# A change to a kernel

A Trainium2 kernel in Tile for eight cores. Each change is traced through the code before it is run; then its result is given, and at the end why.

## The inputs

From the reference program:

~~~python
kernel_name = 'mk_adaln_d1_jaxref_r4_b2df3d'
~~~

The reference program's inputs, by name, type and shape, before any split over the cores:

~~~text
L0_attn_x: bfloat16 [2, 2048, 256]
L0_attn_Wq: bfloat16 [256, 256]
L0_attn_bq: bfloat16 [256]
L0_attn_Aq: bfloat16 [8, 256]
L0_attn_Bq: bfloat16 [256, 8]
L0_attn_Wk: bfloat16 [256, 256]
L0_attn_bk: bfloat16 [256]
L0_attn_Ak: bfloat16 [8, 256]
L0_attn_Bk: bfloat16 [256, 8]
L0_attn_Wv: bfloat16 [256, 256]
L0_attn_bv: bfloat16 [256]
L0_attn_Av: bfloat16 [8, 256]
L0_attn_Bv: bfloat16 [256, 8]
L0_attn_Wo: bfloat16 [256, 256]
L0_attn_bo: bfloat16 [256]
L0_attn_Ao: bfloat16 [8, 256]
L0_attn_Bo: bfloat16 [256, 8]
L0_ffn_gate_w: bfloat16 [8, 256]
L0_ffn_shared_gate: bfloat16 [512, 256]
L0_ffn_shared_up: bfloat16 [512, 256]
L0_ffn_shared_down: bfloat16 [256, 512]
L0_ffn_r_gate: bfloat16 [8, 512, 256]
L0_ffn_r_up: bfloat16 [8, 512, 256]
L0_ffn_r_down: bfloat16 [8, 256, 512]
L0_c: bfloat16 [2, 256]
L0_wmod: bfloat16 [256, 1536]
~~~

## The kernel

This version passes the check below. Parts that the changes do not touch are left out, as marked.

~~~python
import numpy as np
import concourse.bass as bass
import concourse.tile as tile
from concourse import mybir
dt = mybir.dt
AF = mybir.ActivationFunctionType
OP = mybir.AluOpType
F32, F16, BF, I32 = dt.float32, dt.float16, dt.bfloat16, dt.int32
KAPPA = 3.6
EPS = 1e-5
SQRT_MAGIC = 532487669.0
NQ = 128
NB = 3
# ... lines 14 to 26 left out
def kernel(tc: tile.TileContext, ins: dict, outs: list) -> None:
    nc = tc.nc
    P = "L0_attn_"
    x_d = ins[P + "x"]
    out_d = outs[0]
    PS = bass.MemoryType.PSUM
    ET = mybir.EngineType
    with (
        nc.allow_low_precision(reason="16-bit operands of matmuls"),
        tc.manual_schedule(),
        tc.tile_pool(name="sb", bufs=1) as sb,
        tc.tile_pool(name="pp", bufs=4) as pp,
        tc.tile_pool(name="psS", bufs=2, space=PS) as psS,
        tc.tile_pool(name="psA", bufs=1, space=PS) as psA,
        tc.tile_pool(name="psM", bufs=1, space=PS) as psM,
# ... lines 42 to 61 stand in the diff
        for n in ("bq", "bv"):
            rows[n] = pro.tile([1, 16, 32], BF, name="row" + n)
            nc.vector.memset(rows[n][:], 0.0)
        def load_row(n):
            nc.gpsimd.dma_start(rows[n][:, :, 0:16], ins[P + n][:].rearrange("(o h d) -> o h d", o=1, d=16))
# ... lines 67 to 99 stand in the diff
        wgT = sb.tile([128, 2, 4608], BF, name="wgT")
        wuT = sb.tile([128, 2, 4608], BF, name="wuT")
        wdT = sb.tile([128, 4, 2304], BF, name="wdT")
        for dst, rn, sn in ((wgT, "r_gate", "shared_gate"), (wuT, "r_up", "shared_up")):
            nc.sync.dma_start_transpose(dst[:, :, 4096:4608], ins["L0_ffn_" + sn][:, :])
            nc.sync.dma_start_transpose(dst[:, :, 0:4096], ins["L0_ffn_" + rn][:, :, :].rearrange("e f h -> (e f) h"))
        nc.sync.dma_start_transpose(wdT[:, :, 2048:2304], ins["L0_ffn_shared_down"][:, :])
        nc.sync.dma_start_transpose(wdT[:, :, 0:2048], ins["L0_ffn_r_down"][:, :, :].rearrange("e h f -> (e h) f"))
        wkT = pro.tile([128, 2, 16, 32], F16, name="wkT")
        wqT = pro.tile([128, 2, 16, 32], F16, name="wqT")
        wks = pro.tile([128, 2, 16, 32], F16, name="wks")
        for t in (wkT, wqT, wks):
            nc.vector.memset(t[:], 0.0)
        ones = sb.tile([128, 128], BF, name="ones")
        nc.vector.memset(ones[:], 1.0)
        V = [sb.tile([128, 4, 16, 32], BF, name=f"V{j}") for j in range(4)]
# ... lines 116 to 122 stand in the diff
        nc.vector.tensor_copy(id16[:], idb)
        sgn = sb.tile([128, 2], F32, name="sgn")
        nc.vector.tensor_copy(sgn[:], tab[:, 512:514])
        kone, qneg = sgn[:, 0:1], sgn[:, 1:2]
        selF = sb.tile([128, 128], F32, name="selF")
        th = pro.tile([128, 2], F32, name="th")
        sc2 = pro.tile([128, 2], F16, name="sc2")
        sa = sb.tile([128, 2], F32, name="sa")
        ca1 = sb.tile([128, 2], F32, name="ca1")
        ca2 = sb.tile([128, 2], F32, name="ca2")
        def mod_cols(mp, ms):
            for k, m in enumerate(ms):
                for h in range(2):
                    for t in range(2):
                        nc.tensor.matmul(
                            mp[:, 2 * k + h : 2 * k + h + 1],
                            wmod[:, t, 256 * m + 128 * h : 256 * m + 128 * h + 128],
                            sc2[:, t : t + 1],
                            start=(t == 0),
# ... lines 142 to 159 stand in the diff
        rs = pro.tile([128, 16], F32, name="rs")
        nm = pro.tile([128, 16], F32, name="nm")
        z = pro.tile([128, 16, 256], F16, name="z")
        hT = [pro.tile([128, 2, 512], F16, name=f"hT{j}") for j in range(4)]
        def stats(t):
            nc.vector.bn_stats(st[:, t, :], X[t // 4][:, t % 4, :])
            nc.vector.bn_aggr(mv[:, t, :], st[:, t, :])
        def rstd(t0, t1):
            nc.gpsimd.tensor_scalar(out=rs[:, t0:t1], in0=mv[:, t0:t1, 1], scalar1=EPS, scalar2=None, op0=OP.add)
            nc.gpsimd.tensor_tensor(out=rs[:, t0:t1], in0=rs[:, t0:t1], in1=mhalf[:, 0 : t1 - t0], op=OP.pow)
            nc.gpsimd.tensor_scalar(out=nm[:, t0:t1], in0=mv[:, t0:t1, 0], scalar1=-1.0, scalar2=None, op0=OP.mult)
            nc.gpsimd.tensor_mul(nm[:, t0:t1], nm[:, t0:t1], rs[:, t0:t1])
        def norm(t, eng):
            xt = X[t // 4][:, t % 4, :]
            if eng == "act":
                nc.scalar.activation(z[:, t, :], xt, AF.Identity, scale=rs[:, t : t + 1], bias=nm[:, t : t + 1])
            else:
                nc.gpsimd.tensor_scalar(
                    out=z[:, t, :], in0=xt, scalar1=rs[:, t : t + 1], scalar2=nm[:, t : t + 1], op0=OP.mult, op1=OP.add
                )
        def flip(t, tp):
            for cc in range(2):
                nc.tensor.transpose(tp[:, cc, 128 * (t % 4) : 128 * (t % 4) + 128], z[:, t, 128 * cc : 128 * cc + 128], id16[:])
        def modulate(j, tp, a, b, act):
            for cc in range(2):
                if act:
                    nc.scalar.activation(hT[j][:, cc, a:b], tp[:, cc, a:b], AF.Identity, scale=ca1[:, cc : cc + 1], bias=sa[:, cc : cc + 1])
                else:
                    nc.vector.tensor_scalar(
                        out=hT[j][:, cc, a:b], in0=tp[:, cc, a:b], scalar1=ca1[:, cc : cc + 1], scalar2=sa[:, cc : cc + 1], op0=OP.mult, op1=OP.add
# ... lines 190 to 334 stand in the diff
        xr = sb.tile([128, 4, 256], F32, name="xr")
        gwT = sb.tile([128, 2, 8], BF, name="gwT")
        sbm = sb.tile([128, 2], F32, name="sbm")
        cb1 = sb.tile([128, 2], F32, name="cb1")
        iota = sb.tile([128, 8], F32, name="iota")
# ... lines 340 to 430 stand in the diff
                if wide:
                    n = int(np.prod(shape[1:]))
                    esz = 2 if dtype in (F16, BF) else 4
                    t = psS.tile([128, NB * 2048 // esz], dtype, name=name, tag="S")
                    ap = t[0 : shape[0], 0:n]
                    if len(shape) == 3:
                        ap = ap.rearrange("p (a b) -> p a b", a=shape[1])
                    return ap
# ... lines 439 to 458 stand in the diff
                nc.tensor.transpose(tp2[:, cc, :], z2[:, 128 * cc : 128 * cc + 128], id16[:])
            for cc in range(2):
# ... lines 461 to 470 stand in the diff
            nc.vector.max(m8[:], lg[:])
            i8 = wk.tile([128, 8], dt.uint32, name="i8")
            nc.vector.max_index(i8[:], m8[:], lg[:])
            i1 = wk.tile([128, 1], F32, name="i1")
            nc.vector.tensor_copy(i1[:], i8[:, 0:1])
            w9 = wk.tile([128, 9], F16, name="w9")
            nc.vector.tensor_scalar(out=w9[:, 0:8], in0=iota[:], scalar1=i1[:, 0:1], scalar2=None, op0=OP.is_equal)
# ... lines 478 to 587 stand in the diff
                            Pt[:, n, kk * NQ : (kk + 1) * NQ],
                            start=first,
                            stop=(j == 3 and kk == 3),
                            tile_position=(0, 32 * r),
                            skip_group_check=True,
                        )
                    if j == 3 and r == 3:
                        f = finish(g)
                        next(f)
                        fins.append(f)
# ... lines 598 to 605 stand in the diff
                        nc.tensor.matmul(
                            S[:, n, kk * NQ : (kk + 1) * NQ],
                            kT[g][j][32 * r : 32 * r + 17, kk * 128 : (kk + 1) * 128],
                            qT[c][32 * r : 32 * r + 17, g, :],
                            start=True,
                            stop=True,
                            tile_position=(32 * r, 0),
                            skip_group_check=True,
                        )
# ... lines 615 to 624 stand in the diff
        for c in range(4):
            av = psA.tile([128, 4, NQ], F32, name="av", tag="av")
            On = {}
# ... lines 628 to 636 stand in the diff
            if c == 0:
                drain()
                on0 = {}
                for g in range(4):
                    on0[g] = sb.tile([128, NQ], F16, name=f"on0_{g}")
                    nc.gpsimd.tensor_copy(on0[g][:], On[g][:])
                On = on0
                w0_cm.__exit__(None, None, None)
                pro_cm.__exit__(None, None, None)
                wk_cm = tc.tile_pool(name="wk", bufs=2, reuse_waits="tile")
                wk = wk_cm.__enter__()
# ... lines 648 to 650 left out
~~~

## The check

Each version is built for the chip and then run in the instruction-level simulator with its race detector on. The run must end, and the outputs must be finite and agree with the reference within bounds. A version can fail by a data race, a semaphore race, a deadlock, NaN or inf, wrong values, a read of memory that it has not written, or a refusal by the build. The simulator fills memory that was never written with NaN and refuses most reads of bytes that still belong to an earlier tile. Tile gives a tile its slot at its first write; tiles of one tag take their slots in the order in which the code first writes them, while other ready work may be reordered; a deadlock over slots is found when the kernel is built. The race detector takes semaphore waits and drains, with what follows from them, as order. Queue order serves between TensorE's matmuls and transposes, except in the row-tile case below; on another engine it does not order a compute instruction's write after an earlier compute instruction's read, whatever the distance. It also counts as data races, when nothing orders them, two engines on one PSUM bank and 32-partition quadrant, reads included; two matmuls from different row tiles of one tiling mode into one bank and quadrant; and two Pool instructions in which different Q7 cores both read or both write the same 16 partitions, the cores being counted from each operand's start partition. A wait on an engine's compute instruction covers its earlier compute instructions. Most reads of SBUF or PSUM bytes last written under another tensor's name are refused, padding included.

## Change 1, to the kernel above

~~~diff
--- before.py
+++ after.py
@@ -42,20 +42,32 @@
     ):
         pro_cm = tc.tile_pool(name="pro", bufs=1)
         pro = pro_cm.__enter__()
+        cols = [0]
+        def mm(o, lhsT, rhs, **kw):
+            n = 1
+            for d in rhs.shape[1:]:
+                n *= d
+            cols[0] += n
+            nc.tensor.matmul(o, lhsT, rhs, skip_group_check=True, **kw)
         pid = nc.sync.partition_id()
         X = [pro.tile([128, 4, 256], BF, name=f"X{j}") for j in range(4)]
-        W = {n: pro.tile([128, 2, 256], BF, name="W" + n) for n in "kqvo"}
-        A = {n: pro.tile([8, 256], BF, name="A" + n) for n in "kqvo"}
-        B = {n: pro.tile([128, 2, 8], BF, name="B" + n) for n in "kqvo"}
+        WT = {n: pro.tile([128, 2, 256], BF, name="WT" + n) for n in "kqv"}
+        Wo = pro.tile([128, 2, 256], BF, name="Wo")
+        pair_of = {"k": ("kq", 0), "q": ("kq", 1), "v": ("vo", 0), "o": ("vo", 1)}
+        A2, B2 = {}, {}
+        for p2 in ("kq", "vo"):
+            A2[p2] = pro.tile([64, 256], BF, name="A2" + p2)
+            B2[p2] = pro.tile([128, 2, 2, 32], BF, name="B2" + p2)
+            nc.vector.memset(B2[p2][:], 0.0)
         def load_x(j):
             src = x_d[0, bass.ds(((pid + j) % 4) * 512, 512), :]
             nc.sync.dma_start(X[j][:], src.rearrange("(t p) d -> p t d", p=128))
-        def load_w(eng, n):
-            eng.dma_start(W[n][:], ins[P + "W" + n][:, :].rearrange("(t p) c -> p t c", p=128))
         def load_a(eng, n):
-            eng.dma_start(A[n][:], ins[P + "A" + n][:, :])
+            p2, i = pair_of[n]
+            eng.dma_start(A2[p2][32 * i : 32 * i + 8, :], ins[P + "A" + n][:, :])
         def load_b(eng, n):
-            eng.dma_start(B[n][:], ins[P + "B" + n][:, :].rearrange("(t p) c -> p t c", p=128))
+            p2, i = pair_of[n]
+            eng.dma_start(B2[p2][:, :, i, 0:8], ins[P + "B" + n][:, :].rearrange("(t p) c -> p t c", p=128))
         wmod = pro.tile([128, 2, 1536], BF, name="wmod")
         wm_src = ins["L0_wmod"][:, :].rearrange("(t p) c -> p t c", p=128)
         rows = {}
@@ -67,33 +79,29 @@
         tab = sb.tile([128, 514], BF, name="tab")
         nc.gpsimd.dma_start(tab[:], nc.inline_tensor(_constants(), name="cst_tab")[:])
         idb, s1, kmask = tab[:, 0:128], tab[:, 128:256], tab[:, 256:384]
-        load_x(0)
-        load_w(nc.scalar, "k")
         cc_ = pro.tile([128, 2], BF, name="cc_")
         nc.scalar.dma_start(cc_[:], ins["L0_c"][0, :].rearrange("(t p) -> p t", p=128))
-        load_b(nc.sync, "k")
-        load_b(nc.sync, "q")
+        load_x(0)
+        load_b(nc.scalar, "k")
+        load_b(nc.scalar, "q")
+        nc.scalar.preload_act_table_set("exp_and_others")
+        nc.gpsimd.dma_start(wmod[:, :, 0:512], wm_src[:, :, 0:512])
+        nc.sync.dma_start_transpose(WT["k"][:], ins[P + "Wk"][:, :])
+        nc.sync.dma_start_transpose(WT["q"][:], ins[P + "Wq"][:, :])
         load_a(nc.gpsimd, "k")
         load_a(nc.gpsimd, "q")
-        load_w(nc.scalar, "q")
-        nc.scalar.dma_start(wmod[:, :, 0:512], wm_src[:, :, 0:512])
-        nc.scalar.preload_act_table_set("exp_and_others")
+        load_row("bq")
+        nc.sync.dma_start_transpose(WT["v"][:], ins[P + "Wv"][:, :])
         load_x(1)
-        load_w(nc.sync, "v")
-        load_row("bq")
-        load_b(nc.gpsimd, "v")
-        load_a(nc.gpsimd, "v")
         load_x(2)
         load_x(3)
         nc.sync.dma_start(wmod[:, :, 512:1536], wm_src[:, :, 512:1536])
-        load_w(nc.sync, "o")
+        nc.sync.dma_start(Wo[:], ins[P + "Wo"][:, :].rearrange("(t p) c -> p t c", p=128))
         bq_row = rows["bq"][:].rearrange("o h d -> o (h d)")
         bv_row = rows["bv"][:].rearrange("o h d -> o (h d)")
         bo_bc = pro.tile([128, 256], BF, name="bo_bc")
         gwn = pro.tile([8, 256], BF, name="gwn")
         def load_rest():
-            load_b(nc.gpsimd, "o")
-            load_a(nc.gpsimd, "o")
             load_row("bv")
             nc.gpsimd.dma_start(bo_bc[:], ins[P + "bo"][:].partition_broadcast(128))
             nc.gpsimd.dma_start(gwn[:], ins["L0_ffn_gate_w"][:, :])
@@ -116,7 +124,6 @@
         def v_pad(j, eng):
             eng.memset(V[j][:, :, :, 16:32], 0.0)
             eng.memset(V[j][:, :, :, 16:17], 1.0)
-        v_pad(0, nc.gpsimd)
         mhalf = sb.tile([128, 4], F32, name="mhalf")
         nc.gpsimd.memset(mhalf[:], -0.5)
         id16 = sb.tile([128, 128], F16, name="id16")
@@ -142,18 +149,18 @@
                             stop=(t == 1),
                             skip_group_check=True,
                         )
-        def lora_bt(n, bp):
+        bt = {p2: pro.tile([64, 256], BF, name="bt" + p2) for p2 in ("kq", "vo")}
+        def lora_bt(p2, bp):
             for t in range(2):
-                nc.tensor.matmul(bp[:, 128 * t : 128 * t + 128], B[n][:, t, :], idb, start=True, stop=True, skip_group_check=True)
-            bt = pro.tile([8, 256], BF, name="bt" + n)
-            nc.vector.tensor_scalar(out=bt[:], in0=bp, scalar1=2.0, scalar2=None, op0=OP.mult)
-            return bt
-        def wT(n, bt, o):
-            for cc in range(2):
-                for ot in range(2):
-                    oo = o[:, cc, 128 * ot : 128 * ot + 128]
-                    nc.tensor.matmul(oo, W[n][:, ot, 128 * cc : 128 * cc + 128], idb, start=True, stop=False, skip_group_check=True)
-                    nc.tensor.matmul(oo, A[n][:, 128 * cc : 128 * cc + 128], bt[:, 128 * ot : 128 * ot + 128], start=False, stop=True, skip_group_check=True)
+                mm(bp[:, 128 * t : 128 * t + 128], B2[p2][:, t].rearrange("p n r -> p (n r)"), idb, start=True, stop=True)
+            nc.vector.tensor_copy(bt[p2][:], bp)
+        def lora(n, o, a_t=None):
+            p2, i = pair_of[n]
+            rows_ = slice(32 * i, 32 * i + 8)
+            for cc in range(2):
+                mm(o[:, cc, :], A2[p2][rows_, 128 * cc : 128 * cc + 128], bt[p2][rows_, :], start=True, stop=True, tile_position=(32 * i, 0))
+        def w_out(dst, n, o):
+            nc.vector.scalar_tensor_tensor(out=dst, in0=o, scalar=2.0, in1=WT[n][:].rearrange("p c (h d) -> p c h d", d=16), op0=OP.mult, op1=OP.add)
         gm = pro.tile([128, 4, 128], F16, name="gm")
         st = pro.tile([128, 16, 6], F32, name="st")
         mv = pro.tile([128, 16, 2], F32, name="mv")
@@ -190,145 +197,87 @@
                     )
         kT = [[sb.tile([128, 512], F16, name=f"kT{g}_{j}") for j in range(4)] for g in range(4)]
         qT = [sb.tile([128, 4, NQ], F16, name=f"qT{c}") for c in range(4)]
+        done = set()
         def hw(w, cc, g):
             return w[:, cc, 4 * g : 4 * g + 4, :].rearrange("p h d -> p (h d)")
-        def proj_q(c):
-            qp = psM.tile([128, 4, NQ], F32, name="qp", tag="m")
-            for g in range(4):
+        def proj_q(c, g0, ng):
+            gs = range(g0, g0 + ng)
+            qp = psM.tile([128, ng, NQ], F32, name="qp", tag="m")
+            for g in gs:
                 for cc in range(2):
-                    nc.tensor.matmul(qp[:, g, :], hw(wqT, cc, g), hT[0][:, cc, NQ * c : NQ * c + NQ], start=(cc == 0), stop=False, skip_group_check=True)
-                nc.tensor.matmul(qp[:, g, :], bq_row[:, 128 * g : 128 * g + 128], ones[0:1, 0:NQ], start=False, stop=True, skip_group_check=True)
-            qq = pro.tile([128, 4, NQ], F16, name="qq", bufs=2)
-            nc.vector.tensor_scalar(out=qq[:], in0=qp[:], scalar1=0.25, scalar2=None, op0=OP.mult)
-            yield
-            gq = psM.tile([128, 4, NQ], F32, name="gq", tag="m")
-            for g in range(4):
-                nc.tensor.matmul(gq[:, g, :], gm[:, g, :], qq[:, g, :], start=True, stop=True, skip_group_check=True)
-            tq = pro.tile([128, 4, NQ], BF, name="tq", bufs=2)
-            nc.vector.tensor_mul(tq[:], gq[:], qq[:])
-            yield
-            uq = psM.tile([128, 4, NQ], F32, name="uq", tag="m")
-            nc.tensor.matmul(uq[:], s1, tq[:], start=True, stop=True)
-            mm = pro.tile([128, 4, NQ], F32, name="mm", bufs=2)
+                    mm(qp[:, g - g0, :], hw(wqT, cc, g), hT[0][:, cc, NQ * c : NQ * c + NQ], start=(cc == 0), stop=False)
+                mm(qp[:, g - g0, :], bq_row[:, 128 * g : 128 * g + 128], ones[0:1, 0:NQ], start=False, stop=True)
+            qq = pro.tile([128, 4, NQ], F16, name="qq", bufs=2)[:, 0:ng, :]
+            nc.vector.tensor_scalar(out=qq, in0=qp[:], scalar1=0.25, scalar2=None, op0=OP.mult)
+            yield "turn"
+            gq = psM.tile([128, ng, NQ], F32, name="gq", tag="m")
+            for g in gs:
+                mm(gq[:, g - g0, :], gm[:, g, :], qq[:, g - g0, :], start=True, stop=True)
+            tq = pro.tile([128, 4, NQ], BF, name="tq", bufs=2)[:, 0:ng, :]
+            nc.vector.tensor_mul(tq, gq[:], qq)
+            yield "turn"
+            uq = psM.tile([128, ng, NQ], F32, name="uq", tag="m")
+            mm(uq[:], s1, tq, start=True, stop=True)
+            mr = pro.tile([128, 4, NQ], F32, name="mr", bufs=2)[:, 0:ng, :]
             nc.vector.tensor_scalar(
-                out=mm[:].bitcast(I32), in0=uq[:].bitcast(I32), scalar1=0.5, scalar2=SQRT_MAGIC, op0=OP.mult, op1=OP.add
+                out=mr.bitcast(I32), in0=uq[:].bitcast(I32), scalar1=0.5, scalar2=SQRT_MAGIC, op0=OP.mult, op1=OP.add
             )
-            nc.vector.scalar_tensor_tensor(out=qT[c][:], in0=mm[:], scalar=qneg, in1=qq[:], op0=OP.mult, op1=OP.add)
-            yield
+            nc.vector.scalar_tensor_tensor(out=qT[c][:, g0 : g0 + ng, :], in0=mr, scalar=qneg, in1=qq, op0=OP.mult, op1=OP.add)
+            done.update(("q", c, g) for g in gs)
+            yield "turn"
         def k_mm(o, g, j):
             for cc in range(2):
-                nc.tensor.matmul(o, hw(wkT, cc, g), hT[j][:, cc, :], start=(cc == 0), stop=(cc == 1), skip_group_check=True)
+                mm(o, hw(wkT, cc, g), hT[j][:, cc, :], start=(cc == 0), stop=(cc == 1))
         def k_out(o, g, j, act):
             if act:
                 nc.scalar.activation(kT[g][j][:], o, AF.Identity, bias=kone)
             else:
                 nc.vector.tensor_scalar(out=kT[g][j][:], in0=o, scalar1=kone, scalar2=None, op0=OP.add)
-        def v_mm(o, t):
-            for cc in range(2):
-                nc.tensor.matmul(o, hT[t // 4][:, cc, 128 * (t % 4) : 128 * (t % 4) + 128], wvT[:, cc, :], start=(cc == 0), stop=(cc == 1), skip_group_check=True)
-        def v_out(o, t, act):
-            dst = V[t // 4][:, t % 4 : t % 4 + 2, :, 0:16]
-            src = o.rearrange("p (t h d) -> p t h d", t=2, d=16)
-            if act:
-                nc.scalar.copy(dst, src)
-            else:
-                nc.vector.tensor_copy(dst, src)
-        T1 = psS.tile([128, NB, 512], F32, name="T1", tag="S")
-        T2 = psS.tile([128, NB, 512], F32, name="T2", tag="S")
-        tp0 = psA.tile([128, 2, 512], F16, name="tp0", tag="av", padded_shape=[128, 2, 512])
-        nc.scalar.activation(th[:], cc_[:], AF.Tanh, scale=0.5)
-        nc.vector.scalar_tensor_tensor(out=sc2[:], in0=th[:], scalar=1.0, in1=cc_[:], op0=OP.add, op1=OP.mult)
-        stats(0)
-        btk = lora_bt("k", T1[0:8, 0, 0:256])
-        stats(1)
-        rstd(0, 2)
-        wpk = T1[:, 1, :].rearrange("p (c o) -> p c o", c=2)
-        wpq = T1[:, 2, :].rearrange("p (c o) -> p c o", c=2)
-        wT("k", btk, wpk)
-        mod_cols(T2[:, 1, :], (0, 1))
-        norm(0, "act")
-        nc.vector.tensor_copy(wkT[:, :, :, 0:16], wpk.rearrange("p c (h d) -> p c h d", d=16))
-        nc.vector.tensor_scalar(out=ca1[:], in0=T2[:, 1, 2:4], scalar1=0.5, scalar2=1.0, op0=OP.mult, op1=OP.add)
-        nc.vector.tensor_scalar(out=sa[:], in0=T2[:, 1, 0:2], scalar1=0.5, scalar2=None, op0=OP.mult)
-        nc.vector.tensor_mul(ca2[:], ca1[:], ca1[:])
-        stats(2)
-        btq = lora_bt("q", T2[0:8, 2, 0:256])
-        wT("q", btq, wpq)
-        flip(0, tp0)
-        nc.vector.tensor_copy(wqT[:, :, :, 0:16], wpq.rearrange("p c (h d) -> p c h d", d=16))
-        stats(3)
-        rstd(2, 4)
-        for cc in range(2):
-            nc.scalar.activation(
-                wks[:, cc, :, 0:16], wpk[:, cc, :].rearrange("p (h d) -> p h d", d=16), AF.Copy, scale=ca2[:, cc : cc + 1]
-            )
-        modulate(0, tp0, 0, 128, False)
-        gp = T2[:, 0, :].rearrange("p (g m) -> p g m", g=4)
-        for g in range(4):
-            for cc in range(2):
-                nc.tensor.matmul(gp[:, g, :], hw(wkT, cc, g), hw(wks, cc, g), start=(cc == 0), stop=(cc == 1), skip_group_check=True)
-        q0 = proj_q(0)
-        norm(1, "act")
-        norm(2, "act")
-        norm(3, "act")
-        next(q0)
-        nc.vector.tensor_mul(gm[:], gp, kmask.rearrange("p (o m) -> p o m", o=1).to_broadcast([128, 4, 128]))
-        for t in range(1, 4):
-            flip(t, tp0)
-        modulate(0, tp0, 128, 512, True)
-        next(q0)
-        T3 = psS.tile([128, NB, 512], F32, name="T3", tag="S")
-        for g in range(3):
-            k_mm(T3[:, g, :], g, 0)
-        k_out(T3[:, 0, :], 0, 0, True)
-        k_out(T3[:, 1, :], 1, 0, True)
-        next(q0)
+            done.add(("k", g, j))
+        def proj_k(g, j):
+            kp = psM.tile([128, 512], F32, name="kp", tag="m")
+            k_mm(kp[:], g, j)
+            k_out(kp[:], g, j, False)
+            yield "turn"
         wvT = pro.tile([128, 2, 256], F16, name="wvT")
         def wv_prep():
-            T4 = psS.tile([128, NB, 512], F32, name="T4", tag="S")
-            k_mm(T4[:, 0, :], 3, 0)
-            btv = lora_bt("v", T4[0:8, 1, 0:256])
-            wpv = T4[:, 2, :].rearrange("p (c o) -> p c o", c=2)
-            wT("v", btv, wpv)
-            k_out(T3[:, 2, :], 2, 0, False)
-            k_out(T4[:, 0, :], 3, 0, False)
-            nc.vector.tensor_copy(wvT[:], wpv)
-            v_pad(1, nc.gpsimd)
-            nc.gpsimd.tensor_copy(selF[:], tab[:, 384:512])
-        def v_pair(t):
-            vp = psM.tile([128, 512], F32, name="vp", tag="m")
-            v_mm(vp[:, 0:256], t)
-            v_mm(vp[:, 256:512], t + 1)
-            v_out(vp[:], t, False)
-        wv_prep()
-        v_pair(0)
-        v_pair(2)
-        done = {0}
+            wpv = psM.tile([128, 2, 256], F32, name="wpv", tag="m")
+            lora_bt("vo", wpv[0:64, 0, :])
+            yield "turn"
+            wpv = psM.tile([128, 2, 256], F32, name="wpv", tag="m")
+            lora("v", wpv)
+            nc.vector.scalar_tensor_tensor(out=wvT[:], in0=wpv[:], scalar=2.0, in1=WT["v"][:], op0=OP.mult, op1=OP.add)
+            yield "turn"
+        def proj_v(j):
+            for t in (0, 2):
+                vp = psM.tile([128, 512], F32, name="vp", tag="m")
+                for i in range(2):
+                    for cc in range(2):
+                        mm(vp[:, 256 * i : 256 * i + 256], hT[j][:, cc, 128 * (t + i) : 128 * (t + i) + 128], wvT[:, cc, :], start=(cc == 0), stop=(cc == 1))
+                nc.vector.tensor_copy(V[j][:, t : t + 2, :, 0:16], vp[:].rearrange("p (t h d) -> p t h d", t=2, d=16))
+                yield "turn"
+            done.add(("v", j))
         def block(j):
             for t in range(4 * j, 4 * j + 4):
                 stats(t)
-            rstd(4 * j, 4 * j + 4)
-            for t in range(4 * j, 4 * j + 4):
-                norm(t, "pool")
+                if t % 2:
+                    rstd(t - 1, t + 1)
+                    norm(t - 1, "pool")
+                    norm(t, "pool")
+                    yield "soft"
             if j == 1:
                 load_rest()
             if j < 3:
                 v_pad(j + 1, nc.gpsimd)
-            yield
+            yield "soft"
             tp = psM.tile([128, 2, 512], F16, name="tp", tag="m", padded_shape=[128, 2, 512])
             for t in range(4 * j, 4 * j + 4):
                 flip(t, tp)
             modulate(j, tp, 0, 512, False)
-            yield
+            yield "turn"
             for g in range(4):
-                kp = psM.tile([128, 512], F32, name="kp", tag="m")
-                k_mm(kp[:], g, j)
-                k_out(kp[:], g, j, False)
-                yield
-            for t in (4 * j, 4 * j + 2):
-                v_pair(t)
-                yield
-            done.add(j)
+                yield from proj_k(g, j)
+            yield from proj_v(j)
         ga_bc = sb.tile([128, 256], F32, name="ga_bc")
         gb_bc = sb.tile([128, 256], F32, name="gb_bc")
         woT = sb.tile([128, 4, 256], F16, name="woT")
@@ -340,91 +289,114 @@
         def gate_bc(dst, m, half):
             g_ = psM.tile([128, 256], F32, name="g_", tag="m")
             for t in range(2):
-                nc.tensor.matmul(
-                    g_[:], sc2[:, t : t + 1].to_broadcast([128, 128]), wmod[:, t, 256 * m : 256 * m + 256], start=(t == 0), stop=(t == 1)
-                )
+                mm(g_[:], sc2[:, t : t + 1].to_broadcast([128, 128]), wmod[:, t, 256 * m : 256 * m + 256], start=(t == 0), stop=(t == 1))
             gv = pro.tile([128, 256], F32, name="gv", bufs=2)
             nc.vector.tensor_scalar(out=gv[:], in0=g_[:], scalar1=0.5, scalar2=None, op0=OP.mult)
             sg = pro.tile([128, 256], F32, name="sg", bufs=2)
             one = 0.5 if half else 1.0
             nc.gpsimd.tensor_scalar(out=sg[:], in0=gv[:], scalar1=0.0, scalar2=2.0 * one, op0=OP.is_ge, op1=OP.mult)
             ng = pro.tile([128, 256], F32, name="ng", bufs=2)
-            nc.vector.tensor_scalar(out=ng[:], in0=gv[:], scalar1=-1.0, scalar2=0.25, op0=OP.mult, op1=OP.max)
-            nc.vector.tensor_tensor(out=ng[:], in0=gv[:], in1=ng[:], op=OP.max)
+            nc.gpsimd.tensor_scalar(out=ng[:], in0=gv[:], scalar1=-1.0, scalar2=0.25, op0=OP.mult, op1=OP.max)
+            nc.gpsimd.tensor_tensor(out=ng[:], in0=gv[:], in1=ng[:], op=OP.max)
             nc.vector.scalar_tensor_tensor(out=dst[:], in0=sg[:], scalar=-one, in1=ng[:], op0=OP.add, op1=OP.mult)
         def late():
             for e in range(8):
                 nc.gpsimd.memset(iota[:, e : e + 1], float(e))
+            Wop = pro.tile([128, 2, 16, 32], BF, name="Wop")
+            nc.gpsimd.memset(Wop[:], 0.0)
+            nc.gpsimd.tensor_copy(Wop[:, :, :, 0:16], Wo[:].rearrange("p t (h d) -> p t h d", d=16))
+            Aop = pro.tile([64, 16, 32], BF, name="Aop")
+            nc.gpsimd.memset(Aop[:], 0.0)
+            nc.gpsimd.tensor_copy(Aop[32:40, :, 0:16], A2["vo"][32:40, :].rearrange("p (h d) -> p h d", d=16))
+            bto = pro.tile([64, 256], BF, name="bto")
+            nc.gpsimd.tensor_scalar(out=bto[32:40, :], in0=bt["vo"][32:40, :], scalar1=2.0, scalar2=None, op0=OP.mult)
             mp2 = psM.tile([128, 512], F32, name="mp2", tag="m")
             mod_cols(mp2[:, 0:4], (3, 4))
             nc.vector.tensor_scalar(out=sbm[:], in0=mp2[:, 0:2], scalar1=0.5, scalar2=None, op0=OP.mult)
             nc.vector.tensor_scalar(out=cb1[:], in0=mp2[:, 2:4], scalar1=0.5, scalar2=1.0, op0=OP.mult, op1=OP.add)
-            yield
+            yield "turn"
             gate_bc(ga_bc, 2, False)
-            yield
+            yield "turn"
             gate_bc(gb_bc, 5, True)
-            yield
-            Wop = pro.tile([128, 2, 16, 32], BF, name="Wop")
-            nc.gpsimd.memset(Wop[:], 0.0)
-            nc.gpsimd.tensor_copy(Wop[:, :, :, 0:16], W["o"][:].rearrange("p t (h d) -> p t h d", d=16))
-            Aop = pro.tile([8, 16, 32], BF, name="Aop")
-            nc.gpsimd.memset(Aop[:], 0.0)
-            nc.gpsimd.tensor_copy(Aop[:, :, 0:16], A["o"][:].rearrange("p (h d) -> p h d", d=16))
-            bpo = psM.tile([8, 256], F32, name="bpo", tag="m")
-            bto = lora_bt("o", bpo[:])
-            yield
+            yield "turn"
             for g0 in (0, 2):
                 op_ = psM.tile([128, 2, 256], F32, name="op_", tag="m")
                 for g in (g0, g0 + 1):
                     for ot in range(2):
                         o = op_[:, g - g0, 128 * ot : 128 * ot + 128]
-                        nc.tensor.matmul(o, Wop[:, ot, 4 * g : 4 * g + 4, :].rearrange("p h d -> p (h d)"), idb, start=True, stop=False, skip_group_check=True)
-                        nc.tensor.matmul(
-                            o, Aop[:, 4 * g : 4 * g + 4, :].rearrange("p h d -> p (h d)"), bto[:, 128 * ot : 128 * ot + 128],
-                            start=False, stop=True, skip_group_check=True,
+                        mm(o, Wop[:, ot, 4 * g : 4 * g + 4, :].rearrange("p h d -> p (h d)"), idb, start=True, stop=False)
+                        mm(
+                            o, Aop[32:40, 4 * g : 4 * g + 4, :].rearrange("p h d -> p (h d)"), bto[32:40, 128 * ot : 128 * ot + 128],
+                            start=False, stop=True, tile_position=(32, 0),
                         )
                 nc.vector.tensor_mul(woT[:, g0 : g0 + 2, :], op_[:], ga_bc[:].rearrange("p (o c) -> p o c", o=1).to_broadcast([128, 2, 256]))
-                yield
+                yield "turn"
             bvp = psM.tile([128, 4], F32, name="bvp", tag="m")
             for g in range(4):
-                nc.tensor.matmul(bvp[:, g : g + 1], bv_row[:, 128 * g : 128 * g + 128], ones[0:1, 0:1], start=True, stop=True, skip_group_check=True)
+                mm(bvp[:, g : g + 1], bv_row[:, 128 * g : 128 * g + 128], ones[0:1, 0:1], start=True, stop=True)
             bvc = pro.tile([128, 4], F16, name="bvc")
             nc.vector.tensor_copy(bvc[:], bvp[:])
-            yield
+            yield "turn"
             bop = psM.tile([128, 256], F32, name="bop", tag="m")
             for g in range(4):
-                nc.tensor.matmul(bop[:], bvc[:, g : g + 1].to_broadcast([128, 128]), woT[:, g, :], start=(g == 0), stop=(g == 3))
+                mm(bop[:], bvc[:, g : g + 1].to_broadcast([128, 128]), woT[:, g, :], start=(g == 0), stop=(g == 3))
             gbo = pro.tile([128, 256], F32, name="gbo")
-            nc.vector.tensor_mul(gbo[:], ga_bc[:], bo_bc[:])
-            nc.vector.tensor_add(gbo[:], gbo[:], bop[:])
+            gb1 = pro.tile([128, 256], F32, name="gb1")
+            nc.gpsimd.tensor_mul(gb1[:], ga_bc[:], bo_bc[:])
+            nc.vector.tensor_add(gbo[:], gb1[:], bop[:])
             for t in range(4):
                 nc.gpsimd.tensor_add(xr[:, t, :], X[0][:, t, :], gbo[:])
-            yield
-            for cc in range(2):
-                gwp = psM.tile([128, 8], BF, name="gwp", tag="m")
-                nc.tensor.transpose(gwp[:], gwn[:, 128 * cc : 128 * cc + 128], idb[0:8, 0:8])
-                nc.vector.tensor_copy(gwT[:, cc, :], gwp[:])
-            yield
-        bg = [block(1), block(2), block(3), proj_q(1), late(), proj_q(2), proj_q(3)]
+            yield "turn"
+            gwp = psM.tile([128, 2, 8], BF, name="gwp", tag="m")
+            for cc in range(2):
+                nc.tensor.transpose(gwp[:, cc, :], gwn[:, 128 * cc : 128 * cc + 128], idb[0:8, 0:8])
+            nc.vector.tensor_copy(gwT[:], gwp[:])
+            yield "turn"
+        bg = []
         fins = []
         held = [False]
-        def step(k=1):
-            for _ in range(k):
+        credit = [0.0]
+        def piece():
+            while fins or bg:
                 queue = fins if fins and not held[0] else bg
-                while queue:
-                    try:
-                        tok = next(queue[0])
-                        if queue is bg:
-                            held[0] = tok == "held"
-                        break
-                    except StopIteration:
-                        queue.pop(0)
-                        held[0] = False
-                        if fins:
-                            queue = fins
+                if not queue:
+                    return None
+                try:
+                    tok = next(queue[0])
+                    if queue is bg:
+                        held[0] = tok == "held"
+                    return tok
+                except StopIteration:
+                    queue.pop(0)
+                    held[0] = False
+            return None
+        def fill(rate, budget):
+            credit[0] = min(credit[0] + rate, 2.0)
+            c0 = cols[0]
+            while cols[0] - c0 < budget and (held[0] or credit[0] >= 1.0):
+                tok = piece()
+                if tok is None:
+                    break
+                if tok == "turn":
+                    credit[0] -= 1.0
+                if tok == "soft":
+                    break
+        def need(key):
+            while key not in done:
+                assert piece() is not None, key
         def drain():
-            while fins or bg:
-                step()
+            while piece() is not None:
+                pass
+        ov = out_d[:, :, :].rearrange("b (i k p) d -> p (b i) k d", i=4, k=4, p=128)
+        def gather(c, mine, wk):
+            every = wk.tile([128, 8, 256], BF, name="every")
+            with tc.collective(replica_groups=[list(range(8))], shared_outs=[every[:]], sems=1) as cc:
+                (recv,) = cc.sems
+                cc.remote_dma_broadcast_einops(every[:], mine[:], remote_sem=recv, repeat="R p f -> S p R f")
+                cc.wait_inc(recv, 16, acquire=[every[:]])
+            for h in range(2):
+                eng = nc.scalar if h and c == 3 else nc.sync
+                eng.dma_start(ov[:, 4 * h : 4 * h + 4, c, :], every[:, 4 * h : 4 * h + 4, :])
         def post(c, On, wk, wide):
             nq = NQ
             def ptile(shape, dtype, name):
@@ -439,20 +411,21 @@
                 return psM.tile(shape, dtype, name=name, tag="m")[:]
             ap = ptile([128, 256], F32, "ap")
             for g in range(4):
-                nc.tensor.matmul(ap, On[g][:], woT[:, g, :], start=(g == 0), stop=(g == 3))
+                mm(ap, On[g][:], woT[:, g, :], start=(g == 0), stop=(g == 3))
             x1 = wk.tile([128, 256], F32, name="x1")
             nc.vector.tensor_add(x1[:], ap, xr[:, c, :])
-            yield
             s2 = wk.tile([128, 6], F32, name="s2")
             m2 = wk.tile([128, 2], F32, name="m2")
             r2 = wk.tile([128, 1], F32, name="r2")
             nc.vector.bn_stats(s2[:], x1[:])
             nc.vector.bn_aggr(m2[:], s2[:])
-            nc.gpsimd.tensor_scalar(out=r2[:], in0=m2[:, 1:2], scalar1=EPS, scalar2=None, op0=OP.add)
-            nc.gpsimd.tensor_tensor(out=r2[:], in0=r2[:], in1=mhalf[:, 0:1], op=OP.pow)
+            v2 = wk.tile([128, 1], F32, name="v2")
+            nc.vector.tensor_scalar(out=v2[:], in0=m2[:, 1:2], scalar1=EPS, scalar2=None, op0=OP.add)
+            nc.gpsimd.tensor_tensor(out=r2[:], in0=v2[:], in1=mhalf[:, 0:1], op=OP.pow)
+            yield "soft"
             z2 = wk.tile([128, 256], F16, name="z2")
             nc.vector.tensor_scalar(out=z2[:], in0=x1[:], scalar1=m2[:, 0:1], scalar2=r2[:, 0:1], op0=OP.subtract, op1=OP.mult)
-            yield
+            yield "turn"
             tp2 = ptile([128, 2, 128], F16, "tp2")
             h2T = wk.tile([128, 2, nq], F16, name="h2T")
             for cc in range(2):
@@ -461,10 +434,10 @@
                 nc.vector.tensor_scalar(
                     out=h2T[:, cc, :], in0=tp2[:, cc, :], scalar1=cb1[:, cc : cc + 1], scalar2=sbm[:, cc : cc + 1], op0=OP.mult, op1=OP.add
                 )
-            yield
+            yield "turn"
             lp = ptile([128, 8], F32, "lp")
             for cc in range(2):
-                nc.tensor.matmul(lp, h2T[:, cc, :], gwT[:, cc, :], start=(cc == 0), stop=(cc == 1))
+                mm(lp, h2T[:, cc, :], gwT[:, cc, :], start=(cc == 0), stop=(cc == 1))
             lg = wk.tile([128, 8], F32, name="lg")
             nc.vector.tensor_copy(lg[:], lp)
             m8 = wk.tile([128, 8], F32, name="m8")
@@ -478,110 +451,109 @@
             sg1 = wk.tile([128, 1], F32, name="sg1")
             nc.scalar.activation(sg1[:], m8[:, 0:1], AF.Tanh, scale=0.5)
             nc.vector.tensor_scalar(out=w9[:, 8:9], in0=sg1[:], scalar1=0.5, scalar2=0.5, op0=OP.mult, op1=OP.add)
-            yield
+            yield "turn"
             Ar = wk.tile([128, 4, nq], BF, name="Ar")
             As = wk.tile([128, 4, nq], BF, name="As")
             def silu(gu, Ad, f0):
+                if wide:
+                    g_, u_ = gu[:, 0:2, :], gu[:, 2:4, :]
+                else:
+                    gc = wk.tile([128, 4, nq], F32, name="gc")
+                    nc.vector.tensor_copy(gc[:], gu)
+                    g_, u_ = gc[:, 0:2, :], gc[:, 2:4, :]
                 t_ = wk.tile([128, 2, nq], F32, name="t_")
-                nc.scalar.activation(t_[:], gu[:, 0:2, :], AF.Tanh, scale=0.5)
+                nc.scalar.activation(t_[:], g_, AF.Tanh, scale=0.5)
                 gs = wk.tile([128, 2, nq], F32, name="gs")
-                nc.vector.scalar_tensor_tensor(out=gs[:], in0=t_[:], scalar=1.0, in1=gu[:, 0:2, :], op0=OP.add, op1=OP.mult)
-                nc.vector.tensor_mul(Ad[:, f0 : f0 + 2, :], gs[:], gu[:, 2:4, :])
+                if not wide:
+                    yield "turn"
+                nc.vector.scalar_tensor_tensor(out=gs[:], in0=t_[:], scalar=1.0, in1=g_, op0=OP.add, op1=OP.mult)
+                nc.vector.tensor_mul(Ad[:, f0 : f0 + 2, :], gs[:], u_)
+                if wide:
+                    yield "turn"
             for f0 in (0, 2):
                 gu = ptile([128, 4, nq], F32, "gu")
                 for k, wt in ((0, wgT), (1, wuT)):
                     for ft in (f0, f0 + 1):
                         for cc in range(2):
-                            nc.tensor.matmul(
+                            mm(
                                 gu[:, 2 * k + ft - f0, :], wt[:, cc, 4096 + 128 * ft : 4096 + 128 * ft + 128], h2T[:, cc, :],
-                                start=(cc == 0), stop=(cc == 1), skip_group_check=True,
+                                start=(cc == 0), stop=(cc == 1),
                             )
-                silu(gu, As, f0)
-                yield
+                yield from silu(gu, As, f0)
             M = wk.tile([128, 9, nq], F16, name="M")
             order = [8] + list(range(8))
             for e0 in range(0, 9, 4):
                 es = order[e0 : e0 + 4]
                 bp_ = ptile([128, 4, nq], F32, "bp_")
                 for k, e in enumerate(es):
-                    nc.tensor.matmul(bp_[:, k, :], w9[:, e : e + 1].to_broadcast([128, 128]), id16[:], start=True, stop=True, skip_group_check=True)
+                    mm(bp_[:, k, :], w9[:, e : e + 1].to_broadcast([128, 128]), id16[:], start=True, stop=True)
                 if e0 == 0:
                     nc.vector.tensor_copy(M[:, 8, :], bp_[:, 0, :])
                     nc.vector.tensor_copy(M[:, 0:3, :], bp_[:, 1:4, :])
                 else:
                     nc.vector.tensor_copy(M[:, es[0] : es[-1] + 1, :], bp_[:, 0 : len(es), :])
-                yield
+                yield "turn"
             xs = wk.tile([128, 2, nq], F16, name="xs")
             nc.vector.tensor_mul(xs[:], h2T[:], M[:, 8:9, :].to_broadcast([128, 2, nq]))
             xe = wk.tile([128, 8, 2, nq], F16, name="xe")
             for e in range(8):
                 nc.vector.tensor_mul(xe[:, e], xs[:], M[:, e : e + 1, :].to_broadcast([128, 2, nq]))
                 if e % 4 == 3:
-                    yield
+                    yield "soft"
             for f0 in (0, 2):
                 gu = ptile([128, 4, nq], F32, "gu")
                 for k, wt in ((0, wgT), (1, wuT)):
                     for ft in (f0, f0 + 1):
                         for e in range(8):
                             for cc in range(2):
-                                nc.tensor.matmul(
+                                mm(
                                     gu[:, 2 * k + ft - f0, :], wt[:, cc, 512 * e + 128 * ft : 512 * e + 128 * ft + 128], xe[:, e, cc, :],
-                                    start=(e == 0 and cc == 0), stop=(e == 7 and cc == 1), skip_group_check=True,
+                                    start=(e == 0 and cc == 0), stop=(e == 7 and cc == 1),
                                 )
                             if e % 4 == 3:
                                 yield "held"
-                silu(gu, Ar, f0)
-                yield
+                yield from silu(gu, Ar, f0)
             Ae = wk.tile([128, 8, 4, nq], BF, name="Ae")
             for e in range(8):
                 nc.vector.tensor_mul(Ae[:, e], Ar[:], M[:, e : e + 1, :].to_broadcast([128, 4, nq]))
                 if e % 2:
-                    yield
+                    yield "soft"
             yp = ptile([128, 256], F32, "yp")
             for ft in range(4):
-                nc.tensor.matmul(yp, As[:, ft, :], wdT[:, ft, 2048:2304], start=(ft == 0), stop=False, skip_group_check=True)
+                mm(yp, As[:, ft, :], wdT[:, ft, 2048:2304], start=(ft == 0), stop=False)
             for e in range(8):
                 for ft in range(4):
-                    nc.tensor.matmul(yp, Ae[:, e, ft, :], wdT[:, ft, 256 * e : 256 * e + 256], start=False, stop=(e == 7 and ft == 3), skip_group_check=True)
+                    mm(yp, Ae[:, e, ft, :], wdT[:, ft, 256 * e : 256 * e + 256], start=False, stop=(e == 7 and ft == 3))
                 yield "held"
             t1 = wk.tile([128, 256], F32, name="t1")
             nc.vector.tensor_mul(t1[:], yp, gb_bc[:])
             mine = wk.tile([128, 256], BF, name="mine")
             nc.vector.tensor_add(mine[:], t1[:], x1[:])
             gather(c, mine, wk)
-            yield
-        ov = out_d[:, :, :].rearrange("b (i k p) d -> p (b i) k d", i=4, k=4, p=128)
-        def gather(c, mine, wk):
-            every = wk.tile([128, 8, 256], BF, name="every")
-            with tc.collective(replica_groups=[list(range(8))], shared_outs=[every[:]], sems=1) as cc:
-                (recv,) = cc.sems
-                cc.remote_dma_broadcast_einops(every[:], mine[:], remote_sem=recv, repeat="R p f -> S p R f")
-                cc.wait_inc(recv, 16, acquire=[every[:]])
-            for h in range(2):
-                eng = nc.sync if h == 0 else nc.scalar
-                if c < 3:
-                    eng = nc.sync
-                eng.dma_start(ov[:, 4 * h : 4 * h + 4, c, :], every[:, 4 * h : 4 * h + 4, :])
+            yield "turn"
         pend = []
-        def attend(c, units, wk, av, On, steps):
+        LAG = 2
+        def attend(c, units, wk, av, On, rate, budget):
             def finish(g):
                 osb = wk.tile([128, NQ], F32, name="osb", bufs=4)
                 nc.vector.tensor_copy(osb[:], av[:, g, :])
-                yield
+                yield "soft"
                 dp = psM.tile([128, NQ], F32, name="dp", tag="m")
-                nc.tensor.matmul(dp[:], selF[:], osb[:], start=True, stop=True)
+                mm(dp[:], selF[:], osb[:], start=True, stop=True)
+                cols[0] += 3 * NQ
                 rec = wk.tile([128, NQ], F32, name="rec")
                 nc.vector.reciprocal(rec[:], dp[:])
                 on = wk.tile([128, NQ], F16, name="on", bufs=8)
                 nc.vector.tensor_mul(on[:], osb[:], rec[:])
                 On[g] = on
-                yield
-            seen = {}
+                yield "turn"
+            seen = set()
             def flush(Pt, us):
                 for n, (g, j, r) in enumerate(us):
+                    need(("v", j))
                     for kk in range(4):
                         first = r not in seen if c == 0 else (j == 0 and kk == 0)
-                        seen[r] = 1
+                        seen.add(r)
                         nc.tensor.matmul(
                             av[32 * r : 32 * r + 32, g, :],
                             V[j][:, kk, 4 * g + r, :],
@@ -598,8 +570,8 @@
             for i in range(0, len(units), NB):
                 us = units[i : i + NB]
                 for (g, j, r) in us:
-                    while j not in done:
-                        step(1)
+                    need(("q", c, g))
+                    need(("k", g, j))
                 S = psS.tile([128, NB, 512], F32, name="S", tag="S")
                 for kk in range(4):
                     for n, (g, j, r) in enumerate(us):
@@ -615,10 +587,71 @@
                 Pt = pp.tile([128, NB, 512], BF, name="Pt")
                 nc.scalar.activation(Pt[:, 0 : len(us), :], S[:, 0 : len(us), :], AF.Exp)
                 pend.append((flush, Pt, us))
-                if len(pend) > 1:
+                if len(pend) > LAG:
                     f, a, b = pend.pop(0)
                     f(a, b)
-                step(steps)
+                fill(rate, budget)
+        T1 = psS.tile([128, NB, 512], F32, name="T1", tag="S")
+        T2 = psS.tile([128, NB, 512], F32, name="T2", tag="S")
+        tp0 = psA.tile([128, 2, 512], F16, name="tp0", tag="av", padded_shape=[128, 2, 512])
+        wpk = T1[:, 1, :].rearrange("p (c o) -> p c o", c=2)
+        wpq = T1[:, 2, :].rearrange("p (c o) -> p c o", c=2)
+        nc.scalar.activation(th[:], cc_[:], AF.Tanh, scale=0.5)
+        nc.vector.scalar_tensor_tensor(out=sc2[:], in0=th[:], scalar=1.0, in1=cc_[:], op0=OP.add, op1=OP.mult)
+        stats(0)
+        v0 = pro.tile([128, 1], F32, name="v0")
+        nc.vector.tensor_scalar(out=v0[:], in0=mv[:, 0, 1:2], scalar1=EPS, scalar2=None, op0=OP.add)
+        nc.gpsimd.tensor_tensor(out=rs[:, 0:1], in0=v0[:], in1=mhalf[:, 0:1], op=OP.pow)
+        lora_bt("kq", T1[0:64, 0, 0:256])
+        lora("k", wpk)
+        stats(1)
+        lora("q", wpq)
+        w_out(wkT[:, :, :, 0:16], "k", wpk.rearrange("p c (h d) -> p c h d", d=16))
+        mod_cols(T2[:, 1, :], (0, 1))
+        nc.vector.tensor_scalar(out=z[:, 0, :], in0=X[0][:, 0, :], scalar1=mv[:, 0, 0:1], scalar2=rs[:, 0:1], op0=OP.subtract, op1=OP.mult)
+        w_out(wqT[:, :, :, 0:16], "q", wpq.rearrange("p c (h d) -> p c h d", d=16))
+        nc.vector.tensor_scalar(out=ca1[:], in0=T2[:, 1, 2:4], scalar1=0.5, scalar2=1.0, op0=OP.mult, op1=OP.add)
+        nc.vector.tensor_scalar(out=sa[:], in0=T2[:, 1, 0:2], scalar1=0.5, scalar2=None, op0=OP.mult)
+        nc.vector.tensor_mul(ca2[:], ca1[:], ca1[:])
+        for cc in range(2):
+            nc.scalar.activation(wks[:, cc, :, 0:16], wkT[:, cc, :, 0:16], AF.Copy, scale=ca2[:, cc : cc + 1])
+        stats(2)
+        stats(3)
+        rstd(1, 4)
+        flip(0, tp0)
+        modulate(0, tp0, 0, 128, False)
+        gp = T2[:, 0, :].rearrange("p (g m) -> p g m", g=4)
+        for g in range(4):
+            for cc in range(2):
+                mm(gp[:, g, :], hw(wkT, cc, g), hw(wks, cc, g), start=(cc == 0), stop=(cc == 1))
+        for t in range(1, 4):
+            norm(t, "act")
+        qa = proj_q(0, 0, 2)
+        next(qa)
+        nc.vector.tensor_mul(gm[:], gp, kmask.rearrange("p (o m) -> p o m", o=1).to_broadcast([128, 4, 128]))
+        for t in range(1, 4):
+            flip(t, tp0)
+        modulate(0, tp0, 128, 512, True)
+        next(qa)
+        next(qa)
+        T3 = psS.tile([128, NB, 512], F32, name="T3", tag="S")
+        for g in range(2):
+            k_mm(T3[:, g, :], g, 0)
+        k_out(T3[:, 0, :], 0, 0, True)
+        k_out(T3[:, 1, :], 1, 0, True)
+        v_pad(0, nc.gpsimd)
+        load_a(nc.gpsimd, "v")
+        load_a(nc.gpsimd, "o")
+        load_b(nc.gpsimd, "v")
+        load_b(nc.gpsimd, "o")
+        nc.gpsimd.tensor_copy(selF[:], tab[:, 384:512])
+        v_pad(1, nc.gpsimd)
+        def rest0():
+            yield from wv_prep()
+            yield from proj_v(0)
+        bg.extend(
+            [proj_q(0, 2, 2), proj_k(2, 0), proj_k(3, 0), rest0(), block(1), block(2), block(3), proj_q(1, 0, 4), late(), proj_q(2, 0, 4), proj_q(3, 0, 4)]
+        )
         by_block = [(g, j, r) for j in range(4) for g in range(4) for r in range(4)]
         by_group = [(g, j, r) for g in range(4) for j in range(4) for r in range(4)]
         wk_cm = wk = None
@@ -628,9 +661,9 @@
             if c == 0:
                 w0_cm = tc.tile_pool(name="w0", bufs=2)
                 w0 = w0_cm.__enter__()
-                attend(0, by_block, w0, av, On, 2)
+                attend(0, by_block, w0, av, On, 1.4, 1700)
             else:
-                attend(c, by_group, wk, av, On, 2)
+                attend(c, by_group, wk, av, On, 1.2, 1500)
             while pend:
                 f, a, b = pend.pop(0)
                 f(a, b)
~~~

### Trace

1. The diff, hunk by hunk.
 - Setup: the `mm` helper; `WT`, `Wo`; `A2` [64,256] and `B2` [128,2,2,32] pack k/q and v/o, `A2` at rows 0 and 32; `B2` is zeroed on Vector.
 - Loads: `WT` comes by DMA transpose on sync; `wmod` 0:512 is on gpsimd; the v/o A and B loads move later.
 - `v_pad(0)` moves later.
 - `lora_bt`, `lora`, `w_out` replace `wT`; row tiles (0,0) and (32,0).
 - `proj_q` takes a group range; `proj_k`, `proj_v`, `wv_prep`, `block` use psM tag "m"; a `done` set of keys.
 - `late`: `Aop` and `bto` sit at partitions 32:40 and are written by Pool; more gate work goes to Pool.
 - Scheduling: `piece`, `fill`, `need`, `drain`; tokens on yields; LAG 2.
 - `post`: `v2`, `gc`, `silu` as a generator. `gather` moves earlier.
 - Prologue: `T1`, `T2`, `T3`, `tp0` after `attend`'s definition; new rates.

2. Unwritten rows? `B2` is memset whole, then columns 0:8 are loaded. The stationary operand is [128,64], so `bp` has 64 written rows and `nc.vector.tensor_copy(bt[p2][:], bp)` reads only those. `A2` holds rows 0..7 and 32..39, and `lora` reads `slice(32 * i, 32 * i + 8)`, exactly those rows.

3. Values of the weights. The transpose gives `WT[p,cc,o] = W[o,128cc+p]`, the layout that the old identity matmuls gave. The factor 2 left `bt` and returns as `scalar=2.0` in `w_out` and `wv_prep`, and as `scalar1=2.0` in `bto`. Each `scalar_tensor_tensor` has one PSUM input, within the limit on VectorE.

4. Row tiles in PSUM. `lora("k", wpk)` writes T1 bank 1 from row tile 0; `lora("q", wpq)` writes T1 bank 2 from row tile 32. The banks differ. `lora("v")` is row tile 0 alone. In `op_`, the 128-row `Wop` matmul is followed by `Aop` at (32,0) in the same bank; these are two tiling modes, and all row-tiled writes there use row 32. `start=True` clears bits only after the preceding group in that bank is complete, so no partial sum is lost.

5. First chunk's statistics. `rs[:,0:1]` comes from `v0` and a Pool pow; `z[:,0,:]` uses mean and `rs`, not `nm`. `rstd(1, 4)` fills columns 1..3 with three columns of `mhalf`; `norm` for t=1..3 reads those. Blocks use pairs (4,6), (6,8) and so on. `nm[:,0]` is never read.

6. Slots of tag "m", one buffer. Could a yield leave a tile open while another is written? `tp`, `kp`, `vp`, `wpv`, `qp`, `gq`, `uq`, `mp2`, `g_`, `op_` are all read before their yields. In `post`, the expert `gu` and `yp` stay open across `yield "held"`, and `piece` then takes `bg` only. For the narrow `silu`, `nc.vector.tensor_copy(gc[:], gu)` comes before `yield "turn"`, so `gu` is free. No slot cycle appears.

7. Tag "S", two slots of three banks: T1, T2, then T3 in T1's slot after both `w_out` reads, then S in T2's slot after `gm` has read `gp`. `pp` has four slots, and at most three `Pt` wait in `pend`. No cycle there either.

8. `need`. The third `next(qa)` adds ("q",0,0) and ("q",0,1); `k_out` adds ("k",0,0) and ("k",1,0). At unit g=2 `need` finishes `proj_q(0,2,2)` and runs `proj_k(2,0)`. The first `flush` needs ("v",0), which `rest0` adds. Every yield printed carries a token, so `piece` does not return None early.

9. Pool operands at a nonzero start. `late` issues on Pool:
 - `nc.gpsimd.memset(Aop[:], 0.0)`, start 0, 64 partitions: core 2 writes partitions 32..47.
 - `nc.gpsimd.tensor_copy(Aop[32:40, :, 0:16], A2["vo"][32:40, :]...)`, start 32: counted from the operand's start, core 0 reads and writes 32..39.
 - `nc.gpsimd.tensor_scalar(out=bto[32:40, :], in0=bt["vo"][32:40, :], ...)`, again core 0.
 The old `Aop` was [8,...] from partition 0, so both old writes came from core 0. Now the memset and the copy write the same bytes from different cores. The Trainium skill's GPSIMD page states that consecutive Pool instructions are no barrier between cores, and that one which reads partitions a different core wrote in the preceding one needs a wait on the producer's semaphore.

10. What orders those pairs? Memset to copy is a write after write inside one tile, which Tile tracks; it may put a wait there, and such a wait also covers the earlier `Wop` copy, which reads 32..47 with core 2.
 After `bto` the next Pool compute is `sg` in `gate_bc`: it reads `gv[:]` from partition 0, so core 2 reads 32..47, and it writes `sg` there too.
 Its chain is `gv` (Vector) from `g_` (TensorE) from `sc2` and `wmod`, with slot "m" freed by Vector reads of `mp2`. None of these waits on Pool's `bto`.
 The consumer of `bto` is the `op_` matmul, two turns later. So `bto` and `sg` share 16 partitions through cores 0 and 2, both reading and both writing, in different tiles, and no printed dependence joins them. If the detector counts partitions, as its rule is worded, this pair is reported unless something orders it, a wait that Tile adds included. If it counts only overlapping bytes, the `Aop` pair alone remains, and that hangs on Tile's wait.

11. Remaining places. `gwp` transposes start at 0 and 16 bytes, with even runs. All transposing DMAs are on sync, one stream. `gc` adds 2 KiB per `wk` buffer, a small growth. `gather` keeps its receive wait of 16. Lines 648–650 are left out.

12. Values, slots and unwritten reads close. The open place is Pool at partition 32: `bto` against the following `sg`, with the `Aop` memset and copy beside it. The forecast is a data race between Pool instructions in `late`, with real doubt over how widely the detector applies its rule and over which waits Tile adds.

Verdict before the run: it fails with a data race (chance of passing: 45 in 100).

### Result

The version was refused by the build.

~~~text
AssertionError: tensor_tensor on nc.gpsimd: max with in0 dt.float32, in1 dt.float32 and out dt.float32 has no Pool-engine datapath: with a floating-point out the Pool engine runs only pow, or add, subtract and mult on floating-point inputs (neuron-cc: NCC_IBIR766 "the Pool engine only supports pow/add/subtract/mult for float TensorTensor", or NCC_IXCG966 / NCC_IXCG083 when in0 is a 32- or 64-bit integer); use nc.vector.tensor_tensor
~~~

## Trying a fix

The trace never reached this fault. The message refuses a `tensor_tensor` on `nc.gpsimd` with op max, in0, in1 and out all float32: with a floating-point out, Pool runs only pow, add, subtract and mult. The one printed line that fits is in `gate_bc`: `nc.gpsimd.tensor_tensor(out=ng[:], in0=gv[:], in1=ng[:], op=OP.max)`, with `gv` and `ng` both F32. Change 1 moved it from Vector together with the `tensor_scalar` before it. That one also uses max, but against an immediate, and the build traced it first without objecting. The other printed Pool `tensor_tensor` calls use pow, and the Pool `tensor_mul` and `tensor_add` calls are mult and add. One repair is to take the two-tensor max on an engine that has it. Vector did so before, and moving this line alone leaves the remaining gate work on Pool.

~~~diff
--- before.py
+++ after.py
@@ -298,5 +298,5 @@
             ng = pro.tile([128, 256], F32, name="ng", bufs=2)
             nc.gpsimd.tensor_scalar(out=ng[:], in0=gv[:], scalar1=-1.0, scalar2=0.25, op0=OP.mult, op1=OP.max)
-            nc.gpsimd.tensor_tensor(out=ng[:], in0=gv[:], in1=ng[:], op=OP.max)
+            nc.vector.tensor_tensor(out=ng[:], in0=gv[:], in1=ng[:], op=OP.max)
             nc.vector.scalar_tensor_tensor(out=dst[:], in0=sg[:], scalar=-one, in1=ng[:], op0=OP.add, op1=OP.mult)
         def late():
~~~

Vector accepts this max, and Tile orders it after Pool's write of `ng` and before the final `scalar_tensor_tensor`; values and slots stay as they were. No space is added. The main risk is a fault that the refusal hid: the Pool instructions on `Aop[32:40]` and `bto[32:40]` start at partition 32, so core 0 works where core 2 works for full-height neighbours. That may now show as a data race, which keeps the odds near even. Chance of passing: 50 in 100.

The patched version passed the check.

The run confirms that the refusal came from the one two-tensor Pool max in `gate_bc`: with that line on Vector the version builds and passes, though it was not run on a chip. The patch cures the fault and adds no order beyond the data's own. It gives up one instruction of the gate work moved to Pool. The Pool race that the forecast feared did not show, and no other printed place needed mending for the check to pass.

## Why change 1 failed

A Pool `tensor_tensor` with a floating-point output is limited to pow, add, subtract and mult, and a max of two fp32 tensors is none of these. The rule comes from the message. The build ends in an assertion, so there is no program to simulate.

The rule goes by the form of the instruction. The Pool `tensor_scalar` with `op1=OP.max` on the line before stays as it was in the patched version, which builds and passes.

The first kernel ran the same two-tensor max on Vector, and that protected it.

The trace in hindsight. No numbered step examined `gate_bc`'s moved ops. Step 1 notes only "more gate work goes to Pool", step 6 lists `g_` among the slots, and step 10 follows only `sg` and the chain that feeds it. That Pool has a max for two fp32 tensors was assumed unchecked. The diff shows the line leaving `nc.vector` for `nc.gpsimd` with `op=OP.max`, while every other Pool `tensor_tensor` in the print uses `OP.pow`. That contrast marked it for a check; the rule itself is in the message.

Steps 9, 10 and 12 forecast a Pool race from `bto` against `sg` and from the `Aop` memset against its copy. The patched version has both places unchanged and passed the race detector, so neither was a failure of this check. The run shows that something orders `bto` and `sg`, but not what, so it neither confirms nor refutes step 10's statement that no printed dependence joins them.

Two details of the trace are wrong without bearing on the result. Step 1 says that the v and o loads of A and B move later: those of `v` do, but those of `o` move earlier, out of `load_rest`, which `block(1)` calls, to before the first `attend`. Step 10 puts the `op_` matmul two turns after `bto`; three `yield "turn"` lines stand between them.

To carry over. When a change moves an elementwise instruction from Vector to Pool, check its op and dtypes form by form: a floating-point `tensor_tensor` on Pool is limited to pow, add, subtract and mult, even where a `tensor_scalar` with max is accepted.
